# A change to a kernel

A Trainium2 kernel in raw Bass. Each change is traced through the code before it is run; then its result is given, and at the end why.

## The inputs

From the reference program:

~~~python
kernel_name = 'mk_xattn_ffn_d2_seqx_r8_87a907'
~~~

The reference program's inputs, by name, type and shape:

~~~text
x: float32 [16, 128, 128]
ctx_1024: float32 [16, 128, 128]
L0_xattn_Wq: float32 [128, 128]
L0_xattn_bq: float32 [128]
L0_xattn_Wk: float32 [128, 128]
L0_xattn_bk: float32 [128]
L0_xattn_Wv: float32 [128, 128]
L0_xattn_bv: float32 [128]
L0_xattn_Wo: float32 [128, 128]
L0_xattn_bo: float32 [128]
L0_ffn_gate_w: float32 [128, 8]
L0_ffn_gate_b: float32 [8]
L0_ffn_w1: float32 [8, 128, 512]
L0_ffn_b1: float32 [8, 512]
L0_ffn_w2: float32 [8, 512, 128]
L0_ffn_b2: float32 [8, 128]
L0_ffn_ws1: float32 [128, 512]
L0_ffn_bs1: float32 [512]
L0_ffn_ws2: float32 [512, 128]
L0_ffn_bs2: float32 [128]
L1_xattn_Wq: float32 [128, 1024]
L1_xattn_Wk: float32 [128, 1024]
L1_xattn_Wv: float32 [128, 1024]
L1_xattn_Wo: float32 [1024, 128]
L1_xattn_bo: float32 [128]
L1_ffn_Wg: float32 [8, 128]
L1_ffn_W1: float32 [8, 352, 128]
L1_ffn_W2: float32 [8, 352, 128]
L1_ffn_W3: float32 [8, 128, 352]
~~~

## The kernel

This version passes the check below. Parts that the changes do not touch are left out, as marked.

~~~python
from contextlib import ExitStack
import numpy as np
import concourse.bass as bass
from concourse import mybir
F32 = mybir.dt.float32
F32R = mybir.dt.float32r
U32 = mybir.dt.uint32
ALU = mybir.AluOpType
ACT = mybir.ActivationFunctionType
AX_X = mybir.AxisListType.X
B, S, D = 16, 128, 128
TOK = B * S
H = 16
HD0, HD1 = 8, 64
INNER1 = H * HD1
E = 8
HID0, HID1 = 512, 352
E0 = E + 1
EPS = 1e-5
GROUP = 512
NG = TOK // GROUP
BPG = GROUP // S
QUADS = H // 4
UNITS = QUADS * BPG
NU = NG * UNITS
AHEAD = 4
SLOTS = 6
SCALE0 = 1.0 / (D / H) ** 0.5
SCALE1 = HD1 ** -0.5
# ... lines 30 to 34 left out
WCHUNK = WCOLS // 2
RING = 4
LAG = 3
def span(start, size):
    return slice(start, start + size) if isinstance(start, int) else bass.ds(start, size)
def until(eng, sem, value):
    if not isinstance(value, int) or value > 0:
        eng.wait_ge(sem, value)
def group(g):
    return slice(g * GROUP, (g + 1) * GROUP)
def tile(t):
    return slice(t * 128, (t + 1) * 128)
NORMS = [(2 * l + p, g) for l in range(2)
         for p, g in ((0, 0), (0, 1), (0, 2), (1, 0), (0, 3), (1, 1), (1, 2), (1, 3))]
NORM_NO = {item: n for n, item in enumerate(NORMS)}
SPLIT_NO = {item: n for n, item in enumerate(item for item in NORMS if item[0])}
def norm_at(l, n, stage):
    late = {"y_turn": -1, "y_add": 0, "stats": 0, "power": 1, "scale": 2, "turn": 3, "copy": 4,
            "bias": 4, "split": 5}[stage]
    g, u = divmod(n, UNITS)
    at = []
    if g < NG - 1 and u == l + late and n < NU and (l or stage[0] != "y"):
        at.append((2 * l, g + 1))
    if 0 < g < NG and u == 8 - l + late and stage in ("stats", "power", "scale", "turn", "copy", "split"):
        at.append((2 * l + 1, g - 1))
    return at
def side_jobs(layer):
    at = {-1: [("V", b) for b in range(BPG)]}
    for n in range(NU):
        g, u = divmod(n, UNITS)
        at[n] = []
# ... lines 66 to 77 left out
    at[NU] = [("O", BPG * (NG - 1) + b) for b in range(BPG)]
    return at
ROUTES = [(0, 0, B)] + [(1, BPG * g, BPG) for g in range(NG)]
def route_at(l, n):
# ... lines 82 to 84 left out
    if n in (NU, NU + 1):
        return NG - 1, ("rows_turn",) if n == NU else ("rows_copy",)
    if u in (6, 7) and g > 1:
        return g - 1, ("rows_turn",) if u == 6 else ("rows_copy",)
    return g, {12: ("logits",), 13: (0, 1, 2), 14: (3, 4, 5), 15: (6, 7)}.get(u, ()) if g else ()
class Turns:
    def __init__(self, psum, filled, read):
        self.psum, self.filled, self.read = psum, filled, read
        self.order, self.taken = [], 0
    def before(self, job):
        self.order.append(job)
        return len(self.order) - 1
    def upto(self, job):
        assert self.order[self.taken] == job, (self.order[self.taken], job)
        self.taken += 1
        return self.taken
    def done(self, job):
        return self.order.index(job) + 1
def build(nc, a, out):
    gate_rows = nc.dram_tensor("gate_rows", [2, E, TOK], F32, kind="Internal").ap()
    with ExitStack() as ctx:
        def sb(name, shape, dt=F32, stack=ctx):
            return stack.enter_context(nc.sbuf_tensor(name, shape, dt))
        def sem(name):
            return ctx.enter_context(nc.semaphore(name))
        bank = [ctx.enter_context(nc.psum_tensor(f"bank{i}", [128, GROUP], F32)) for i in range(8)]
# ... lines 111 to 113 left out
        xt_hi, xt_lo = sb("xt_hi", [128, TOK], F32R), sb("xt_lo", [128, TOK], F32R)
        ct = sb("ct", [128, TOK])
        ct_hi, ct_lo = sb("ct_hi", [128, TOK], F32R), sb("ct_lo", [128, TOK], F32R)
        y = sb("y", [128, TOK])
        ident = sb("ident", [128, 128])
        zeros = sb("zeros", [128, WCHUNK])
# ... lines 120 to 130 left out
        b2 = sb("b2", [128, E0])
        bo = [sb(f"bo{l}", [128, D]) for l in range(2)]
        b1 = [sb(f"b1_{i}", [128, JOBS0]) for i in range(2)]
        negmax, total, rtotal = [sb(n, [128, SLOTS * 4]) for n in ("negmax", "total", "rtotal")]
# ... lines 135 to 142 stand in the diff
        dve, pool_own = sem("dve"), sem("pool_own")
        ct_split = sem("ct_split")
        norm_in, pow_done, xn_ready = sem("norm_in"), sem("pow_done"), sem("xn_ready")
        xt_ready = sem("xt_ready")
        bank2, bank3, bank6, bank7 = [Turns(bank[i], sem(f"bank{i}_filled"), sem(f"bank{i}_read")) for i in (2, 3, 6, 7)]
        bo_added = sem("bo_added")
        aw_in, aw_split = sem("aw_in"), sem("aw_split")
# ... lines 150 to 153 left out
        def seq(ins):
            dve_n[0] += 1
            ins.then_inc(dve, 1)
            return dve_n[0]
        def norm_stats(v, phase, g):
# ... lines 159 to 161 left out
            elif phase == 2:
                v.wait_ge(bank7.read, bank7.done(("y", 0, g)))
            else:
                last = ("O", phase // 2, (g + 1) * BPG - 1)
                turns = layers[phase // 2][0].side_turns(*last[::2])
                v.wait_ge(turns.read, turns.done(last))
# ... lines 168 to 174 left out
            v.tensor_scalar(veps[:, tiles[0]:tiles[0] + BPG], var, EPS, None, ALU.add).then_inc(norm_in, 1)
# ... lines 176 to 179 left out
        def norm_scale(v, phase, g):
            v.wait_ge(pow_done, NORM_NO[phase, g] + 1)
            for t in range(g * BPG, (g + 1) * BPG):
                ins = v.tensor_scalar(xn[:, tile(t)], x[:, tile(t)], meanvar[:, 2 * t:2 * t + 1],
                                      rstd[:, t:t + 1], ALU.subtract, ALU.mult)
            ins.then_inc(xn_ready, 1)
        def norm_turn(pe, phase, g):
            until(pe, bank6.read, bank6.before(("norm", phase, g)))
            pe.wait_ge(xn_ready, NORM_NO[phase, g] + 1)
            for b in range(BPG):
                ins = pe.transpose(bank[6][:, tile(b)], xn[:, tile(g * BPG + b)], ident[:, :])
            ins.then_inc(bank6.filled, 1)
# ... lines 192 to 235 left out
        def route_vector(v, r, step):
# ... lines 237 to 286 left out
            elif step == 7:
                v.tensor_tensor(combine[:, 0:E * nt], hot[0][:, 0:E * nt], hot[1][:, 0:E * nt],
                                ALU.add).then_inc(combined, 1)
                return
            route_k[0] = k
        def rows_vector(v, r):
            l, t0, nt = ROUTES[r]
            v.wait_ge(bank7.filled, bank7.upto(("rows", r)))
            until(v, stored, 16 * r)
            v.tensor_copy(combine_t[0:E * nt, :], bank[7][0:E * nt, 0:128]).then_inc(bank7.read, 1)
# ... lines 297 to 299 left out
        def route_sync(sp, r):
            l, t0, nt = ROUTES[r]
            sp.wait_ge(bank7.read, bank7.done(("rows", r)))
            rows = gate_rows[l].rearrange("e (t s) -> e t s", t=B)[:, t0:t0 + nt, :]
            src = combine_t[0:E * nt, :]
            sp.dma_start(rows if nt < B else rows.rearrange("e t s -> (e t) s"), src).then_inc(stored, 16)
            sp.wait_ge(stored, 16 * (r + 1))
        class Attention:
            def __init__(self, l, stack):
# ... lines 309 to 311 left out
                self.w_loaded = s("w_loaded")
                self.scored, self.maxed, self.exped = s("scored"), s("maxed"), s("exped")
                self.inverted, self.normed = s("inverted"), s("normed")
# ... lines 315 to 321 stand in the diff
                if l == 0:
                    self.w = {w: b_("w" + w, [128, D]) for w in "kqv"}
                    self.wo = b_("wo", [128, QUADS * D])
                    self.bias = {w: b_("b" + w, [128, 1]) for w in "qk"}
                    self.bq_scaled, self.bv = b_("bq_scaled", [128, 1]), b_("bv", [128, D])
                    self.q = [b_(f"q{i}_", [128, GROUP]) for i in range(2)]
                    self.all_k = [b_(f"all_k{i}_", [128, GROUP]) for i in range(2)]
                    self.k = [b_(f"k{i}_", [128, BPG * 4 * S]) for i in range(2)]
# ... lines 330 to 338 stand in the diff
                self.side_at = side_jobs(l)
                self.out_per = 4 if l == 0 else 2
            def qk_turns(self, block, job):
                return bank3 if block < 2 and job % 2 else bank6
# ... lines 343 to 345 left out
            def qk_at(self, n):
                if self.l == 0:
                    g, u = divmod(n, UNITS)
                    return [(QUADS * (g + 1), u - 5)] if u in (5, 6) and g < NG - 1 else []
                block, job = divmod(n + 9, 4)
                return [(block, job)] if 2 <= block < QUADS * NG else []
        def three(pe, ps, w_hi, w_lo, m_hi, m_lo):
            pe.matmul(ps, w_lo, m_hi, start=True, stop=False)
            pe.matmul(ps, w_hi, m_lo, start=False, stop=False)
            return pe.matmul(ps, w_hi, m_hi, start=False, stop=True)
        def att_tensor(pe, A):
            l = A.l
            def qk_job(block, job):
                g, quad = divmod(block, QUADS)
                m = group(g)
                turns = A.qk_turns(block, job)
                until(pe, turns.read, turns.before(("qk", l, block, job)))
                if l == 0:
                    w = "kq"[job]
                    if w == "k":
                        pe.wait_ge(ct_in[g], 16)
                    else:
                        pe.wait_ge(bank6.read, bank6.done(("norm", 0, g)))
# ... lines 369 to 382 stand in the diff
                side_ps = turns.psum[:, 0:D if name == "O" or l == 0 else 256]
                if name == "V" and l == 0:
                    t = item
                    pe.wait_ge(ct_in[t // BPG], 16)
                    ins = pe.matmul(side_ps, ct[:, t * S:(t + 1) * S], A.w["v"][:, :], start=True, stop=True)
                elif name == "V":
                    g, u = divmod(item, UNITS)
# ... lines 390 to 396 stand in the diff
                    parts = QUADS if l == 0 else 8
                    for i in range(parts):
                        ins = pe.matmul(side_ps, A.ot[:, i * GROUP + b * S:i * GROUP + (b + 1) * S],
                                        A.wo[:, i * D:(i + 1) * D], start=(i == 0), stop=(i == parts - 1))
# ... lines 401 to 407 stand in the diff
                    turns = A.qk_turns(*queries)
                    pe.wait_ge(turns.read, turns.done(("qk", 0) + queries))
                    pe.wait_ge(A.keys_v, block + 1)
                    pe.wait_ge(A.keys_p, block + 1)
# ... lines 412 to 427 stand in the diff
                if n < 2:
                    spare = (bank2, bank3)[n]
                    pe.wait_ge(spare.read, len(spare.order))
                until(pe, A.turned_v if n % 2 else A.turned_a, n // 2)
                for j in range(4):
                    ins = pe.transpose(bank[2 + n % 2][:, j * 128:(j + 1) * 128],
                                       A.p[n % SLOTS][:, j * 128:(j + 1) * 128], ident[:, :])
                ins.then_inc(A.turned, 1)
            def weigh(n):
                block, b = divmod(n, BPG)
                quad = block % QUADS
# ... lines 439 to 441 left out
                ps = bank[4 + chunk % 2]
# ... lines 443 to 445 left out
                turns = A.side_turns("V", v_item)
                pe.wait_ge(turns.read, turns.done(("V", l, v_item)))
                pt = A.pt[n % 2]
                for j in range(4):
                    if l == 0:
                        at = (b * H + 4 * quad + j) * 32
                        ins = pe.matmul(ps[32 * j:32 * j + 32, b * 128:(b + 1) * 128], A.v[:, at:at + 32],
                                        pt[:, j * 128:(j + 1) * 128], start=True, stop=True)
                    else:
                        pair, half = divmod(j, 2)
                        at = b * 256 + j * 64
                        col = pair * 256 + (b % 2) * 128
                        ins = pe.matmul(ps[64 * half:64 * half + 64, col:col + 128],
                                        A.v[block % 2][:, at:at + 64],
                                        pt[:, j * 128:(j + 1) * 128], start=True, stop=True)
                ins.then_inc(A.weighed, 1)
            if l == 0:
# ... lines 463 to 469 stand in the diff
                qk_job(0, job)
                side_job(*values[job])
# ... lines 472 to 482 left out
            if l:
                pe.wait_ge(layers[0][1].y_added, NG * (E0 - 1))
            for n in range(NU + 2):
# ... lines 486 to 491 left out
                if n < NU:
                    for job in A.side_at[n]:
                        if job[0] == "V":
                            side_job(*job)
                if n >= 2:
                    weigh(n - 2)
                for item in norm_at(l, n, "turn"):
                    norm_turn(pe, *item)
                if n < NU:
                    for job in A.side_at[n]:
                        if job[0] == "O":
                            side_job(*job)
                for phase, g in norm_at(l, n, "y_turn"):
                    y_turn(pe, 0, g)
                r, steps = route_at(l, n)
                if "rows_turn" in steps:
                    rows_tensor(pe, r)
# ... lines 509 to 512 left out
        def att_scalar(act, A):
            l = A.l
            def exps(n):
# ... lines 516 to 518 left out
                for j in range(4):
                    col = (n % SLOTS) * 4 + j
                    ins = act.activation(A.p[n % SLOTS][:, j * 128:(j + 1) * 128],
                                         bank[n % 2][:, j * 128:(j + 1) * 128], ACT.Exp,
                                         bias=negmax[:, col:col + 1], scale=1.0, accum_out=total[:, col:col + 1])
                ins.then_inc(A.exped, 1)
            def copy_out(n):
                act.wait_ge(A.turned, n + 1)
                until(act, A.weighed, n - 1)
                act.activation(A.pt[n % 2][:, :], bank[2 + n % 2][:, :], ACT.Copy).then_inc(A.turned_a, 1)
            def qk_copy(block, job):
                quad = block % QUADS
                turns = A.qk_turns(block, job)
                act.wait_ge(turns.filled, turns.upto(("qk", l, block, job)))
                if l == 0:
                    g, w = block // QUADS, "kq"[job]
                    out_, bias, scale = ((A.q, A.bq_scaled, SCALE0) if w == "q" else (A.all_k, A.bias["k"], 1.0))
                    until(act, A.scored, UNITS * (g - 1))
                    act.activation(out_[g % 2][:, :], turns.psum[:, :], ACT.Identity, bias=bias[:, :],
# ... lines 538 to 554 stand in the diff
                act.wait_ge(layers[0][1].h_used, layers[0][1].per * E0)
            for job in range(A.qk_jobs):
                qk_copy(0, job)
            if l:
                act.wait_ge(layers[0][1].y_added, NG * (E0 - 1))
# ... lines 560 to 574 left out
                    copy_out(n - 1)
        def att_pool(p, A):
            l = A.l
# ... lines 578 to 586 stand in the diff
                p.wait_ge(bank6.read, bank6.done(("qk", 0, QUADS * g, 0)))
                until(p, A.scored, BPG * (block - 1))
                kk = A.k[block % 2][:, :].rearrange("p (b h s) -> p b h s", b=BPG, h=4)[:, :, j, :]
                ins = p.tensor_tensor(kk, A.all_k[g % 2][:, :].rearrange("p (b s) -> p b s", b=BPG),
                                      masks[:, 4 * quad + j:4 * quad + j + 1].rearrange("p (b s) -> p b s", b=1)
                                      .to_broadcast([128, BPG, S]), ALU.mult)
                if j == 3:
                    ins.then_inc(A.keys_p, 1)
# ... lines 595 to 599 left out
            for n in range(NU):
# ... lines 601 to 603 left out
                p.tensor_tensor(pr, pr, rtotal[:, s:s + 4].rearrange("p (h o) -> p h o", o=1).to_broadcast([128, 4, 128]),
                                ALU.mult).then_inc(A.normed, 1)
# ... lines 606 to 614 left out
        def att_vector(v, A):
# ... lines 616 to 631 left out
            def out_copy(chunk):
# ... lines 633 to 638 left out
                ps = bank[4 + chunk % 2]
                if l == 0:
                    v.tensor_copy(A.ot[:, c * GROUP:(c + 1) * GROUP], ps[:, :]).then_inc(A.out_copied, 1)
                else:
                    quad, half = divmod(c, 2)
                    o = A.ot[:, 2 * quad * GROUP:(2 * quad + 2) * GROUP].rearrange("p (i s) -> p i s", i=2)
                    v.tensor_copy(o[:, :, half * 256:(half + 1) * 256],
                                  ps[:, :].rearrange("p (i s) -> p i s", i=2)).then_inc(A.out_copied, 1)
            def head_keys(block, j):
                g, quad = divmod(block, QUADS)
                v.wait_ge(bank6.read, bank6.done(("qk", 0, QUADS * g, 0)))
                until(v, A.scored, BPG * (block - 1))
                kk = A.k[block % 2][:, :].rearrange("p (b h s) -> p b h s", b=BPG, h=4)[:, :, j, :]
                ins = v.tensor_scalar(kk, A.all_k[g % 2][:, :].rearrange("p (b s) -> p b s", b=BPG),
                                      masks[:, 4 * quad + j:4 * quad + j + 1], None, ALU.mult)
                if j == 1:
                    ins.then_inc(A.keys_v, 1)
            def side(name, item):
                turns = A.side_turns(name, item)
                v.wait_ge(turns.filled, turns.upto((name, l, item)))
                side_ps = turns.psum[:, 0:D if name == "O" or l == 0 else 256]
                if name == "V" and l == 0:
                    b = item % BPG
                    until(v, A.weighed, UNITS * (item // BPG) - BPG + b + 1 if item >= BPG else 0)
                    if item < BPG:
                        v.wait_ge(A.cleared, 1)
                    vv = A.v[:, b * 512:(b + 1) * 512].rearrange("p (h c) -> p h c", h=H)[:, :, 0:HD0]
                    v.tensor_tensor(vv, side_ps.rearrange("p (h c) -> p h c", h=H),
                                    A.bv[:, :].rearrange("p (h c) -> p h c", h=H), ALU.add).then_inc(turns.read, 1)
                elif name == "V":
                    block, b = divmod(item, BPG)
                    until(v, A.weighed, item - 8 + 1)
                    v.tensor_copy(A.v[block % 2][:, b * 256:(b + 1) * 256], side_ps).then_inc(turns.read, 1)
                else:
                    t = item
# ... lines 674 to 687 stand in the diff
                if 0 < n <= NU:
                    for job in A.side_at[n - 1]:
                        side(*job)
# ... lines 691 to 695 left out
                if 0 in steps:
                    route_vector(v, r, 0)
                if n + 2 < NU:
# ... lines 699 to 704 stand in the diff
                    head_keys(n // 4 + 2, n % 4 - 1)
                if n > 2 and (n - 2) % A.out_per == 0:
                    out_copy((n - 2) // A.out_per - 1)
# ... lines 708 to 719 left out
        class Experts:
            def __init__(self, l, stack):
# ... lines 722 to 732 left out
                b_ = lambda name, shape, dt=F32: sb(name + n, shape, dt, stack)
                self.gate = [b_(f"gate{i}_", [128, TOK]) for i in range(2)]
                self.h = [b_(f"h{i}_", [128, GROUP]) for i in range(RING)]
                self.h_hi = [b_(f"hh{i}_", [128, GROUP], F32R) for i in range(RING)]
# ... lines 737 to 747 stand in the diff
                self.weighted = b_("weighted", [128, GROUP])
                self.w_in, self.rounded, self.raw_split = s("w_in"), s("rounded"), s("raw_split")
                self.gate_in = [s("gate_in_a"), s("gate_in_b")]
# ... lines 751 to 764 left out
        def load_gates(sp, X, s, i):
            until(sp, X.y_read, NG * (s - 1))
            e = s - 1 if X.l == 0 else s
# ... lines 768 to 774 stand in the diff
                for i in range(n):
                    s = 2 * pair + i
                    load_weights(sp, X, s)
                    if X.l == 0:
                        sp.wait_ge(X.hi_done, X.per * (s - 1))
                        sp.dma_start(b1[i][:, :], a["b1"][span(s * 128, 128), :]).then_inc(X.bias_in[i], 16)
# ... lines 781 to 795 stand in the diff
            body((X.n - 1) // 2, 2 - X.n % 2)
        def split_weights(p, X, e, i, chunk, low):
            c = slice(chunk * X.cols // 2, (chunk + 1) * X.cols // 2)
            if not low:
# ... lines 800 to 802 left out
                p.tensor_tensor(w_hi[i][:, c], w_raw[:, c], zeros[:, 0:X.cols // 2], ALU.add).then_inc(X.rounded, 1)
                return
            p.wait_ge(X.rounded, 2 * e + chunk + 1)
            p.tensor_tensor(w_lo[i][:, c], w_raw[:, c], w_hi[i][:, c].bitcast(F32), ALU.subtract).then_inc(X.raw_split, 1)
        def ffn_pool(p, X):
            norm_power(p, 2 * X.l + 1, NG - 1)
            def body(pair, n):
                for i in range(n):
                    for chunk in range(2):
                        for low in range(2):
                            split_weights(p, X, 2 * pair + i, i, chunk, low)
            with p.Fori(1, (X.n - 1) // 2) as pair:
                body(pair, 2)
# ... lines 816 to 831 stand in the diff
                width = X.width(hb)
                m = slice(tg * GROUP, (tg + 1) * GROUP)
                c = slice(hb * 128, hb * 128 + width)
                if j % X.per == 0:
                    pe.wait_ge(X.raw_split, 2 * e + 2)
                if isinstance(e, int) and e == 0 and j == 2 - X.l:
                    for spare in (bank2, bank3):
                        pe.wait_ge(spare.read, len(spare.order))
                if isinstance(e, int) and e == 0 and hb == 0:
                    pe.wait_ge(xt_ready, SPLIT_NO[2 * X.l + 1, tg] + 1)
                if X.l == 0:
                    until(pe, X.hi_done, base + j - 3)
                    three(pe, bank[j % 4][0:width, :], X.w(w_hi, i, "in", c), X.w(w_lo, i, "in", c),
                          xt_hi[:, m], xt_lo[:, m]).then_inc(X.h_ps, 1)
                else:
                    until(pe, X.multiplied, base + j - 1)
                    for k, w in enumerate(("in", "up")):
                        ins = three(pe, bank[2 * (j % 2) + k][0:width, :], X.w(w_hi, i, w, c), X.w(w_lo, i, w, c),
                                    xt_hi[:, m], xt_lo[:, m])
                    ins.then_inc(X.h_ps, 1)
            def outward(j, base, ubase):
                i = (j // X.per) % 2
                tg, hb = divmod(j % X.per, X.nb)
                width = X.width(hb)
                unit = j // X.nb
                ps = bank[4 + unit % 2]
# ... lines 858 to 862 left out
                hi, lo = X.w(w_hi, i, "out", wc, width), X.w(w_lo, i, "out", wc, width)
# ... lines 864 to 866 left out
                pe.matmul(ps[:, :], hi, hh, start=False, stop=(hb == X.nb - 1)).then_inc(X.h_used, 1)
            def body(pair, n):
                e0 = 2 * pair
                base, ubase = X.per * e0, NG * e0
                first, last = isinstance(pair, int) and pair == 0, isinstance(pair, int) and pair > 0
                for j in range(n * X.per):
# ... lines 873 to 875 left out
                    if first and j == 4:
                        norm_turn(pe, 2 * X.l + 1, NG - 1)
                    if first and j == X.logits_at:
# ... lines 879 to 884 stand in the diff
                        norm_turn(pe, 2, 0)
            X.loop(pe, body)
            tail = X.n - 1 if X.n % 2 else X.n - 2
# ... lines 888 to 892 left out
        def ffn_scalar(act, X):
            def body(pair, n):
                e0 = 2 * pair
                base = X.per * e0
                first, last = isinstance(pair, int) and pair == 0, isinstance(pair, int) and pair > 0
# ... lines 898 to 904 stand in the diff
                    e, hb = e0 + j // X.per, j % X.nb
                    width = X.width(hb)
                    r = j % RING
                    act.wait_ge(X.h_ps, base + j + 1)
                    if X.l == 0:
                        bias = b1[j // X.per][:, hb:hb + 1]
                        if j % X.per == 0:
                            act.wait_ge(X.bias_in[j // X.per], pair * 16 + 16)
                        until(act, X.lo_done, base + j - 3)
                        act.activation(X.h[r][:, :], bank[r][:, :], ACT.Gelu, bias=bias).then_inc(X.acted, 1)
                        until(act, X.h_used, base + j - 3)
                        act.activation(X.h_hi[r][:, :], bank[r][:, :], ACT.Gelu, bias=bias).then_inc(X.hi_done, 1)
                        continue
                    until(act, X.multiplied, base + j - 3)
                    act.activation(X.act[r][0:width, :], bank[2 * (j % 2)][0:width, :], ACT.Silu).then_inc(X.acted, 1)
                    if not (isinstance(e0, int) and e0 == 0 and j == 0):
                        high(base, j - 1)
            def high(base, j):
# ... lines 923 to 925 left out
                act.activation(X.h_hi[r][0:width, :], X.h[r][0:width, :], ACT.Copy).then_inc(X.hi_done, 1)
# ... lines 927 to 929 left out
        def ffn_vector(v, X):
            norm_stats(v, 2 * X.l + 1, NG - 1)
            def low(base, j):
# ... lines 933 to 935 left out
                v.tensor_tensor(X.h_lo[r][0:width, :], X.h[r][0:width, :], X.h_hi[r][0:width, :].bitcast(F32),
                                ALU.subtract).then_inc(X.lo_done, 1)
            def gather(p, j):
                e0, base, ubase = 2 * p, 2 * X.per * p, 2 * NG * p
                unit = j // X.nb
                tg = unit % NG
# ... lines 942 to 944 left out
                v.wait_ge(X.h_used, base + j + 1)
                ps = bank[4 + unit % 2]
                if isinstance(e, int) and e == 0:
                    if X.l == 0:
                        v.tensor_scalar(y[:, m], ps[:, :], b2[:, 0:1], None, ALU.add).then_inc(X.y_read, 1)
                    else:
# ... lines 951 to 958 stand in the diff
                    v.scalar_tensor_tensor(out=X.weighted[:, :], in0=ps[:, :], scalar=b2[:, span(e, 1)], in1=gate,
                                           op0=ALU.add, op1=ALU.mult).then_inc(X.y_read, 1)
                else:
                    v.tensor_tensor(X.weighted[:, :], ps[:, :], gate, ALU.mult).then_inc(X.y_read, 1)
                v.wait_ge(X.y_read, ubase + unit + 1)
                v.tensor_tensor(y[:, m], y[:, m], X.weighted[:, :], ALU.add).then_inc(X.y_added, 1)
            def body(p, n):
                base = 2 * X.per * p
                zero, last = isinstance(p, int) and p == 0, isinstance(p, int) and p > 0
                for j in range(n * X.per):
# ... lines 969 to 972 left out
                    if zero:
                        for step in X.steps_at.get(j, ()):
                            route_vector(v, X.route, step)
                    if zero and j == X.rows_at + 1:
# ... lines 977 to 982 stand in the diff
                        norm_stats(v, 2, 0)
                    if last and X.l == 0 and j == X.turn_at[0] + 4:
# ... lines 985 to 989 left out
                    else:
# ... lines 991 to 993 left out
                        v.tensor_tensor(X.h[r][0:width, :], bank[2 * (j % 2) + 1][0:width, :], X.act[r][0:width, :],
                                        ALU.mult).then_inc(X.multiplied, 1)
                        if not (zero and j == 0):
                            low(base, j - 1)
                    done = j - LAG - 1
# ... lines 999 to 1011 left out
        layers = []
# ... lines 1013 to 1025 left out
        block = ctx.enter_context(nc.Block())
        @block.tensor
        def _(pe):
# ... lines 1029 to 1085 left out
        def _(p):
# ... lines 1087 to 1095 left out
        def _(v):
# ... lines 1097 to 1106 left out
def kernel(**inputs):
# ... lines 1108 to 1110 left out
    rows = np.arange(128)
# ... lines 1112 to 1119 left out
    arrays = {
# ... lines 1121 to 1132 left out
        "gw0": f["L0_ffn_gate_w"], "gb": f["L0_ffn_gate_b"].reshape(1, E),
        "w_0": np.concatenate([np.concatenate([f["L0_ffn_ws1"][None], f["L0_ffn_w1"]]).reshape(E0 * 128, HID0),
                               chunks(np.concatenate([f["L0_ffn_ws2"][None], f["L0_ffn_w2"]]), HID0)], axis=1),
# ... lines 1136 to 1142 stand in the diff
                               f["L1_ffn_W2"].transpose(0, 2, 1).reshape(E * 128, HID1),
                               chunks(f["L1_ffn_W3"].transpose(0, 2, 1), JOBS1 * 128)], axis=1),
    }
# ... lines 1146 to 1155 left out
~~~

## The check

Each version is built for the chip and then run in the instruction-level simulator with its race detector on. The run must end, and the outputs must be finite and agree with the reference within bounds. A version can fail by a data race, a semaphore race, a deadlock, NaN or inf, wrong values, a read of memory that it has not written, or a refusal by the build. The simulator fills memory that was never written with NaN and refuses most reads of bytes that still belong to an earlier tile.

## Change 1, to the kernel above

~~~diff
--- before.py
+++ after.py
@@ -135,8 +135,8 @@
         w_raw = sb("w_raw", [128, WCOLS])
         w_hi = [sb(f"w_hi{i}", [128, WCOLS], F32R) for i in range(2)]
         w_lo = [sb(f"w_lo{i}", [128, WCOLS], F32R) for i in range(2)]
-        aw_hi = {w: sb("aw_hi_" + w, [128, INNER1], F32R) for w in "qkv"}
-        aw_lo = {w: sb("aw_lo_" + w, [128, INNER1], F32R) for w in "qkv"}
+        wkq_hi, wkq_lo = sb("wkq_hi", [128, H * D], F32R), sb("wkq_lo", [128, H * D], F32R)
+        wv_hi, wv_lo = sb("wv_hi", [128, INNER1], F32R), sb("wv_lo", [128, INNER1], F32R)
         wo1 = sb("wo1", [128, 8 * D])
         x_in, ct_in = [sem(f"x_in{g}") for g in range(NG)], [sem(f"ct_in{g}") for g in range(NG)]
         const_in, late_in, wo1_in = sem("const_in"), sem("late_in"), sem("wo1_in")
@@ -315,7 +315,7 @@
                 self.turned, self.turned_a, self.turned_v = s("turned"), s("turned_a"), s("turned_v")
                 self.weighed, self.out_copied = s("weighed"), s("out_copied")
                 self.cleared = s("cleared")
-                self.keys_v, self.keys_p = s("keys_v"), s("keys_p")
+                self.keys_v, self.keys_p, self.keys_high = s("keys_v"), s("keys_p"), s("keys_high")
                 b_ = lambda name, shape, dt=F32: sb(name + n, shape, dt, stack)
                 self.p = [b_(f"p{i}_", [128, 512]) for i in range(SLOTS)]
                 self.pt = [b_(f"pt{i}_", [128, 512]) for i in range(2)]
@@ -330,9 +330,9 @@
                     self.v = b_("v", [128, BPG * H * 32])
                     self.ot = b_("ot", [128, QUADS * GROUP])
                 else:
-                    self.hi, self.lo, self.wo = aw_hi, aw_lo, wo1
-                    self.q = [b_(f"q{i}_", [128, 2 * GROUP]) for i in range(2)]
-                    self.k = [b_(f"k{i}_", [128, 2 * BPG * 2 * S]) for i in range(2)]
+                    self.wo = wo1
+                    self.k_hi = [b_(f"k_hi{i}_", [128, BPG * 4 * S], F32R) for i in range(2)]
+                    self.k_lo = [b_(f"k_lo{i}_", [128, BPG * 4 * S], F32R) for i in range(2)]
                     self.v = [b_(f"v{i}_", [128, BPG * 256]) for i in range(2)]
                     self.ot = b_("ot", [128, 8 * GROUP])
                 self.qk_jobs = 2 if l == 0 else 4
@@ -369,14 +369,10 @@
                     pe.matmul(turns.psum[:, :], A.w[w][:, :], (xt if w == "q" else ct)[:, m],
                               start=True, stop=True).then_inc(turns.filled, 1)
                     return
-                w, at = "qk"[job // 2], (2 * quad + job % 2) * 128
-                hi, lo = (xt_hi, xt_lo) if w == "q" else (ct_hi, ct_lo)
-                if w == "q":
-                    pe.wait_ge(xt_ready, SPLIT_NO[2, g] + 1)
-                else:
-                    pe.wait_ge(ct_split, g + 1)
-                three(pe, turns.psum[:, :], A.hi[w][:, at:at + 128], A.lo[w][:, at:at + 128],
-                      hi[:, m], lo[:, m]).then_inc(turns.filled, 1)
+                at = slice((4 * quad + job) * D, (4 * quad + job + 1) * D)
+                pe.wait_ge(ct_split, g + 1)
+                three(pe, turns.psum[:, :], wkq_hi[:, at], wkq_lo[:, at],
+                      ct_hi[:, m], ct_lo[:, m]).then_inc(turns.filled, 1)
             def side_job(name, item):
                 turns = A.side_turns(name, item)
                 until(pe, turns.read, turns.before((name, l, item)))
@@ -390,7 +386,7 @@
                     quad, b = divmod(u, BPG)
                     t = g * BPG + b
                     c, w = slice(t * S, (t + 1) * S), slice(quad * 256, (quad + 1) * 256)
-                    ins = three(pe, side_ps, ct_hi[:, c], ct_lo[:, c], A.hi["v"][:, w], A.lo["v"][:, w])
+                    ins = three(pe, side_ps, ct_hi[:, c], ct_lo[:, c], wv_hi[:, w], wv_lo[:, w])
                 else:
                     g, b = divmod(item, BPG)
                     pe.wait_ge(A.out_copied, (g + 1) * UNITS // A.out_per - (1 if l and b < 2 else 0))
@@ -401,7 +397,7 @@
                 ins.then_inc(turns.filled, 1)
             def score(n):
                 block, b = divmod(n, BPG)
-                q, k = A.q[(block // QUADS if l == 0 else block) % 2], A.k[block % 2]
+                g = block // QUADS
                 ps = bank[n % 2]
                 if l == 0:
                     queries = block - block % QUADS, 1
@@ -412,16 +408,14 @@
                 else:
                     turns = A.qk_turns(block, 3)
                     pe.wait_ge(turns.read, turns.done(("qk", l, block, 3)))
+                    pe.wait_ge(xt_ready, SPLIT_NO[2, g] + 1)
                 until(pe, A.exped, n - 1)
-                if l == 0:
-                    ins = pe.matmul(ps[:, :], q[:, b * S:(b + 1) * S], k[:, b * 512:(b + 1) * 512],
-                                    start=True, stop=True)
+                keys = slice(b * 512, (b + 1) * 512)
+                if l == 0:
+                    ins = pe.matmul(ps[:, :], A.q[g % 2][:, tile(b)], A.k[block % 2][:, keys], start=True, stop=True)
                 else:
-                    for pair in range(2):
-                        at = (pair * BPG + b) * 256
-                        ins = pe.matmul(ps[:, pair * 256:(pair + 1) * 256],
-                                        q[:, pair * GROUP + b * S:pair * GROUP + (b + 1) * S],
-                                        k[:, at:at + 256], start=True, stop=True)
+                    t, k_hi, k_lo = tile(g * BPG + b), A.k_hi[block % 2], A.k_lo[block % 2]
+                    ins = three(pe, ps[:, :], xt_hi[:, t], xt_lo[:, t], k_hi[:, keys], k_lo[:, keys])
                 ins.then_inc(A.scored, 1)
             def turn(n):
                 pe.wait_ge(A.normed, n + 1)
@@ -463,7 +457,8 @@
                 pe.wait_ge(A.w_loaded, 16 * A.n_loads)
             else:
                 pe.wait_ge(wo1_in, 16)
-                pe.wait_ge(aw_split, 6)
+                pe.wait_ge(aw_split, 2)
+                pe.wait_ge(bank7.read, bank7.done(("heads", H // 2 - 1)))
                 pe.wait_ge(layers[0][1].hi_done, layers[0][1].per * E0)
             values = A.side_at[-1]
             for job in range(A.qk_jobs):
@@ -538,17 +533,9 @@
                                    scale=scale).then_inc(turns.read, 1)
                     return
                 until(act, A.scored, BPG * (block - 1))
-                pair = job % 2
-                if job < 2:
-                    act.activation(A.q[block % 2][:, pair * GROUP:(pair + 1) * GROUP], turns.psum[:, :], ACT.Copy,
-                                   scale=SCALE1).then_inc(turns.read, 1)
-                    return
-                k = A.k[block % 2][:, pair * 1024:(pair + 1) * 1024].rearrange("p (b h s) -> p b h s", b=BPG, h=2)
-                ps = turns.psum[:, :].rearrange("p (b s) -> p b s", b=BPG)
-                if block < 2:
-                    act.wait_ge(A.cleared, 1 + block)
-                act.activation(k[0:64, :, 0, :], ps[0:64], ACT.Copy)
-                act.activation(k[64:128, :, 1, :], ps[64:128], ACT.Copy).then_inc(turns.read, 1)
+                hi = A.k_hi[block % 2][:, :].rearrange("p (b h s) -> p b h s", b=BPG, h=4)[:, :, job, :]
+                act.activation(hi, turns.psum[:, :].rearrange("p (b s) -> p b s", b=BPG), ACT.Copy
+                               ).then_inc(A.keys_high, 1)
             if l == 0:
                 act.wait_ge(A.cleared, 2)
             else:
@@ -578,9 +565,6 @@
             if l == 0:
                 p.memset(A.v[:, :], 0.0).then_inc(A.cleared, 1)
             else:
-                p.wait_ge(layers[0][1].h_used, layers[0][1].per * E0)
-                for i in range(2):
-                    p.memset(A.k[i][:, :], 0.0).then_inc(A.cleared, 1)
                 add_bias(p, 2, 0)
             def head_keys(block, j):
                 g, quad = divmod(block, QUADS)
@@ -674,14 +658,26 @@
                     xs = x[:, t * D:(t + 1) * D]
                     v.wait_ge(bo_added, NG * l + t // BPG + 1)
                     v.tensor_tensor(xs, side_ps, xs, ALU.add).then_inc(turns.read, 1)
+            def keys_low(block, job):
+                turns = A.qk_turns(block, job)
+                v.wait_ge(A.keys_high, 4 * block + job + 1)
+                part = lambda buf: buf[:, :].rearrange("p (b h s) -> p b h s", b=BPG, h=4)[:, :, job, :]
+                v.tensor_tensor(part(A.k_lo[block % 2]), turns.psum[:, :].rearrange("p (b s) -> p b s", b=BPG),
+                                part(A.k_hi[block % 2]).bitcast(F32), ALU.subtract).then_inc(turns.read, 1)
             if l == 0:
                 for block in range(2):
                     for j in range(2):
                         head_keys(block, j)
-            for job in A.side_at[-1]:
+            for i, job in enumerate(A.side_at[-1]):
+                if l:
+                    keys_low(0, i)
                 side(*job)
             for n in range(4):
                 row_max(n)
+                if l and n >= 1:
+                    keys_low(1, n - 1)
+            if l:
+                keys_low(1, 3)
             for n in range(2):
                 invert(n)
             for n in range(NU + 3):
@@ -699,6 +695,9 @@
                     invert(n + 2)
                 if n <= NU and n and (n - 1) % 2:
                     copy_out(n - 1)
+                if l and n <= NU:
+                    for job in A.qk_at(n - 1):
+                        keys_low(*job)
                 if n + 4 < NU:
                     row_max(n + 4)
                 if l == 0 and n % 4 in (1, 2) and n // 4 + 2 < QUADS * NG:
@@ -737,11 +736,11 @@
                 self.h_lo = [b_(f"hl{i}_", [128, GROUP], F32R) for i in range(RING)]
                 self.act = [b_(f"act{i}_", [128, GROUP]) for i in range(RING)] if l else None
                 if l == 0:
-                    self.aw_raw = {w: b_("aw_raw_" + w, [128, INNER1]) for w in "qkv"}
+                    self.aw_raw = {w: b_("aw_raw_" + w, [128, INNER1]) for w in "vqk"}
                 self.bias_in = [s("bias_in_a"), s("bias_in_b")]
                 self.route = 0 if l == 0 else NG
-                self.logits_at, self.rows_at = (7, 13) if l == 0 else (6, 10)
-                self.steps_at = ({8: (0, 1), 9: (2, 3), 11: (4, 5), 12: (6, 7)} if l == 0 else
+                self.logits_at, self.rows_at = (6, 12) if l == 0 else (6, 10)
+                self.steps_at = ({7: (0, 1), 8: (2, 3), 10: (4, 5), 11: (6, 7)} if l == 0 else
                                  {7: (0, 1, 2), 8: (3, 4, 5), 9: (6, 7)})
                 last = self.per if l else 0
                 self.turn_at = [last + self.nb * (g + 1) + LAG + 1 for g in range(1 if l == 0 else 2)]
@@ -768,7 +767,7 @@
             row = gate_rows[X.l, span(e, 1), :] if not isinstance(e, int) else gate_rows[X.l, e:e + 1, :]
             sp.dma_start(X.gate[i][:, :], row.to_broadcast([128, TOK])).then_inc(X.gate_in[i], 16)
         def load_gates_part(sp, X, g):
-            sp.dma_start(X.gate[0][:, group(g)], gate_rows[1, 0:1, group(g)].to_broadcast([128, GROUP])
+            sp.dma_start(X.gate[1 - X.l][:, group(g)], gate_rows[X.l, 0:1, group(g)].to_broadcast([128, GROUP])
                          ).then_inc(X.gate_part_in[g], 16)
         def ffn_sync(sp, X):
             def body(pair, n):
@@ -781,15 +780,17 @@
                     load_gates(sp, X, s, i)
             if X.l == 0:
                 route_sync(sp, 0)
+                for g in range(NG):
+                    load_gates_part(sp, X, g)
             else:
                 for g in range(NG - 1):
                     load_gates_part(sp, X, g)
                 route_sync(sp, NG)
                 load_gates_part(sp, X, NG - 1)
-            load_gates(sp, X, 1, 1)
+                load_gates(sp, X, 1, 1)
             if X.l == 0:
                 sp.dma_start(wo1[:, :], a["wo1"]).then_inc(wo1_in, 16)
-                for w in "qkv":
+                for w in "vqk":
                     sp.dma_start(X.aw_raw[w][:, :], a[f"w{w}1"]).then_inc(aw_in, 16)
             with sp.Fori(1, (X.n - 1) // 2) as p:
                 body(p, 2)
@@ -816,16 +817,27 @@
             body((X.n - 1) // 2, 2 - X.n % 2)
             if X.l == 0:
                 p.wait_ge(aw_in, 48)
-                k = 0
-                for w in "kqv":
-                    for c in (slice(0, 512), slice(512, 1024)):
-                        k += 1
-                        p.tensor_tensor(aw_hi[w][:, c], X.aw_raw[w][:, c], zeros[:, 0:512], ALU.add
-                                        ).then_inc(pool_own, 1)
-                        p.wait_ge(pool_own, k + 1)
-                        p.tensor_tensor(aw_lo[w][:, c], X.aw_raw[w][:, c], aw_hi[w][:, c].bitcast(F32),
-                                        ALU.subtract).then_inc(aw_split, 1)
+                for i in range(2):
+                    c = slice(512 * i, 512 * (i + 1))
+                    p.tensor_tensor(wv_hi[:, c], X.aw_raw["v"][:, c], zeros[:, 0:512], ALU.add).then_inc(pool_own, 1)
+                    p.wait_ge(pool_own, i + 2)
+                    p.tensor_tensor(wv_lo[:, c], X.aw_raw["v"][:, c], wv_hi[:, c].bitcast(F32),
+                                    ALU.subtract).then_inc(aw_split, 1)
                 norm_power(p, 2, 0)
+        def head_weights_tensor(pe, X, i):
+            pe.wait_ge(aw_in, 48)
+            until(pe, bank7.read, bank7.before(("heads", i)))
+            for k in range(2):
+                rows, c = slice(64 * k, 64 * (k + 1)), tile(i)
+                ins = pe.matmul(bank[7][:, tile(k)], X.aw_raw["k"][rows, c], X.aw_raw["q"][rows, c], start=True, stop=True)
+            ins.then_inc(bank7.filled, 1)
+        def head_weights_vector(v, i):
+            c = slice(256 * i, 256 * (i + 1))
+            v.wait_ge(bank7.filled, bank7.upto(("heads", i)))
+            k = seq(v.tensor_scalar(wkq_hi[:, c], bank[7][:, 0:256], SCALE1, None, ALU.mult))
+            v.wait_ge(dve, k)
+            v.scalar_tensor_tensor(out=wkq_lo[:, c], in0=bank[7][:, 0:256], scalar=SCALE1, in1=wkq_hi[:, c].bitcast(F32),
+                                   op0=ALU.mult, op1=ALU.subtract).then_inc(bank7.read, 1)
         def ffn_tensor(pe, X):
             def hidden(e, i, j, base):
                 tg, hb = divmod(j % X.per, X.nb)
@@ -879,6 +891,8 @@
                         logits_tensor(pe, X.route)
                     if first and j == X.rows_at:
                         rows_tensor(pe, X.route)
+                    if last and X.l == 0 and j < H // 2:
+                        head_weights_tensor(pe, X, j)
                     if last and j in X.turn_at:
                         y_turn(pe, X.l, X.turn_at.index(j))
                     if last and X.l == 0 and j == X.turn_at[0] + 5:
@@ -898,7 +912,7 @@
                 for j in range(n * X.per):
                     if first and j == 5:
                         norm_copy(act, 2 * X.l + 1, NG - 1)
-                    if X.l == 0 and first and j == 11:
+                    if X.l == 0 and first and j == 10:
                         route_scalar(act)
                     if X.l == 0 and last and j == X.turn_at[0] + 6:
                         norm_copy(act, 2, 0)
@@ -951,8 +965,10 @@
                         v.wait_ge(X.gate_part_in[tg], 16)
                         v.tensor_tensor(y[:, m], ps[:, :], X.gate[0][:, m], ALU.mult).then_inc(X.y_read, 1)
                     return
-                if tg == 0:
-                    v.wait_ge(X.gate_in[i], 16 * (p + i))
+                if X.l == 0 and isinstance(e, int) and e == 1:
+                    v.wait_ge(X.gate_part_in[tg], 16)
+                elif tg == 0:
+                    v.wait_ge(X.gate_in[i], 16 * (p + i * X.l))
                 gate = X.gate[i][:, m]
                 until(v, X.y_added, ubase + unit - NG)
                 if X.l == 0:
@@ -977,6 +993,8 @@
                         rows_vector(v, X.route)
                     if zero and X.l == 0 and j in (18, 22, 26, 30):
                         split_context(v, (j - 18) // 4)
+                    if last and X.l == 0 and 1 <= j <= H // 2:
+                        head_weights_vector(v, j - 1)
                     if last and j - 1 in X.turn_at:
                         y_add(v, X.l, X.turn_at.index(j - 1))
                     if last and X.l == 0 and j == X.turn_at[0] + 1:
@@ -1136,7 +1154,9 @@
         "b1": np.concatenate([f["L0_ffn_bs1"][None], f["L0_ffn_b1"]]).reshape(E0, JOBS0, 128).transpose(0, 2, 1)
                 .reshape(E0 * 128, JOBS0),
         "b2": np.concatenate([f["L0_ffn_bs2"][None], f["L0_ffn_b2"]]).T,
-        "wq1": f["L1_xattn_Wq"], "wk1": f["L1_xattn_Wk"], "wv1": f["L1_xattn_Wv"],
+        "wq1": f["L1_xattn_Wq"].T.reshape(H // 2, 128, D).transpose(1, 0, 2).reshape(128, -1),
+        "wk1": f["L1_xattn_Wk"].T.reshape(H // 2, 128, D).transpose(1, 0, 2).reshape(128, -1),
+        "wv1": f["L1_xattn_Wv"],
         "wo1": f["L1_xattn_Wo"].reshape(8, 128, D).transpose(1, 0, 2).reshape(128, 8 * D),
         "gw1": f["L1_ffn_Wg"].T,
         "w_1": np.concatenate([f["L1_ffn_W1"].transpose(0, 2, 1).reshape(E * 128, HID1),
~~~

### Trace

1. The diff, in order.
- `aw_hi/aw_lo` give way to `wkq_hi/lo` [128, 2048] and `wv_hi/lo` [128, 1024].
- New semaphore `keys_high`. Layer 1 loses `q`, and `k` becomes `k_hi/k_lo` (F32R).
- `qk_job`, `side_job`, `score`: four jobs per block from `wkq`; scores multiply `xt_hi/lo` by the keys.
- PE prologue waits `aw_split` 2 and the bank7 read of `("heads", 7)`.
- ScalarE writes `k_hi`; the k memsets go; VectorE gains `keys_low`.
- Layer 0 routing moves one job earlier; its first gates arrive in four parts in `gate[1]`.
- Pool splits only wv. New `head_weights_tensor/vector` on bank 7, called in layer 0's last body.
- `wq1` and `wk1` host layouts change.

2. Shared space: before, 6 × 4 KiB = 24 KiB. After, 2 × 8 + 2 × 4 = 24 KiB. Layer 1 attention goes from q 8 + k 16 KiB to 32 KiB, a growth of 8 KiB. Parts of the allocations are left out, so no exact total can be formed. The printed large buffers come to roughly 124 KiB shared and 72 KiB for this stack, under the usable 208 KiB.

3. Is the algebra right? `aw_raw["k"][r, 128i+d]` = Wk[d, 128i+r], and q likewise. The matmul over 64 rows gives out[m, n] = sum Wk[m, r]·Wq[n, r] for head 2i+k, in bank columns 128k. VectorE writes columns 256i to 256i+255, so head h stands at 128h. `qk_job` reads `(4 * quad + job) * D`. Its product with ct gives keys [n, s], and xt times that is the score. SCALE1 enters once, in both hi and lo. The values hold.

4. Gates: layer 0 has X.n = 9, with bodies p = 0, 1..3, 4. Expert slot 1 waits `gate_part_in[tg]` 16 each, filled from row 0, which is s − 1 = 0. For p = 1, i = 1 the wait is 16·1 and one `gate_in[1]` load has been made; at p = 3 it is 48 after three. `gate_in[0]` waits 16p, up to 64 at p = 4. Layer 1 keeps its early load and 16(p + 1). The definition of `gate_part_in` is left out.

5. Routing shift: logits 7→6, vector steps 8, 9, 11, 12→7, 8, 10, 11, ScalarE 11→10, rows 13→12. `norm_turn` is at 4 and `norm_copy` at 5, both before logits at 6. ScalarE reaches 10 after job 9, which needs `h_used` 6, that is outward(5), already issued around PE job 8. VectorE waits for step 4 at its job 10. No cycle shows.

6. Bank 7 order in the last body: PE heads 0..7 at j = 0..7, then y_turn at turn_at = 0 + 4 + 3 + 1 = 8. VectorE takes heads at j = 1..8 and y_add at 9. `upto` sees the same order. Heads i waits until the previous read count has arrived, so PE and VectorE do not meet in the bank. `wkq_lo` has one PSUM tensor and one SBUF tensor, legal; the `wkq_hi` it reads is fenced by `seq` and `v.wait_ge(dve, k)`.

7. Inside one heads job, what orders the two matmuls?
`rows, c = slice(64 * k, 64 * (k + 1)), tile(i)` and `pe.matmul(bank[7][:, tile(k)], X.aw_raw["k"][rows, c], X.aw_raw["q"][rows, c], ...)`.
For k = 0 both operands start at SBUF partition 0 with K = 64; for k = 1 they start at partition 64 with K = 64. The page "TensorE: Matmul & The Clock Gate" of the Trainium skill says the row tile follows the operands' start partition, and that matmuls in distinct row groups run concurrently, starting about 4 ns apart. So these are row tiles (0) and (64). Both outputs are partitions 0..127 of bank 7, columns 0..127 and 128..255: all four quadrants of one bank.
Does issue order save it? The Trainium skill's page "PSUM — Partial Sum Buffer" says different row tiles may not access one PSUM bank at the same time, that software must synchronise them, and that such a pair raises a collision even at different columns. Only the second matmul carries `then_inc(bank7.filled, 1)`; no wait lies between k = 0 and k = 1. In-order completion does not prevent overlap. Nothing printed closes this.

8. Do other matmuls already do that? `weigh` in layer 0 writes ps[32j:32j+32] with K = 128, which are column tiles; layer 1 uses 64-column halves with K = 128, also column tiles. FFN widths of 96 start at row 0, overlapping row groups. The heads pair is the first with disjoint row tiles in one bank.

9. Key split: ScalarE waits `scored` BPG·(block − 1); block 2 waits 4, so block 0's scores are finished before `k_hi[0]` is rewritten. VectorE waits `keys_high` 4·block + job + 1: 9 for (2, 0), 64 for (15, 3). It reads the PSUM bank after ScalarE is done and only then releases it. PE waits for job 3's read; jobs 0..2 precede it on the strict FIFO of VectorE. All four heads write all 128 partitions, so the removed memsets leave no unwritten bytes.

10. Vector order in the prologue: row_max(0), row_max(1), keys_low(1, 0), and so on. PE's matching lines 472 to 482 are left out; an interleaving of score(n) with job (1, n) would satisfy it. The loop uses `qk_at(n - 1)`, giving (2, 0) at n = 0 and (2, 1) at n = 1.

11. Weights: `aw_in` 48 means all three DMAs have landed, waited by PE and Pool. Pool waits `pool_own` 2, then 3, after one earlier increment, matching the removed k + 1 with k = 1. PE waits `aw_split` 2 and heads 7 before layer 1 reads them. `xt_hi` is guarded by the new `xt_ready` wait in `score`.

12. Weighing: arithmetic, counts and turns hold in the printed lines. The fault is step 7's pair: every one of the eight heads jobs issues two matmuls from row tiles 0 and 64 into bank 7 with no wait between. It is expected to be reported as a PSUM bank conflict in layer 0's last expert body. The remaining doubt is whether the detector models row tiles; otherwise the numbers would come out right.

Verdict before the run: it fails with a data race (chance of passing: 30 in 100).

### Result

The version failed with a data race.

~~~text
PsumBankConflict: PSUM bank conflict (core 0): PE WRITE(bank7) and the earlier PE WRITE(bank7) both use PSUM bank 7, partitions 0-31, and nothing orders them: the earlier instruction is PE instruction #1479 and engine PE is only synchronized with PE instructions through #1457. PSUM collision: two Tensor Engine matmuls from different row tiles (stationary operands at SBUF partitions 0 and 64, tiling mode 64x128) write the same PSUM bank quadrant (partitions 0-127 and 0-127) without ordering. The PE array runs different row tiles of one tiling mode concurrently; on trn2 this is NRT error 1004 (PSUM_COLLISION) at 4 or more fp32 columns per matmul and silently wrong sums at 1-2 columns.
Prior Instruction I-2082 :  PE Matmult wait:S[bank7_read]>=30 out=[dt.float32@bank7_set:[[512, 128], [1, 128]]] in=[dt.float32@aw_raw_q_x0_set:[[1024, 64], [1, 128]], dt.float32@aw_raw_k_x0_set:[[1024, 64], [1, 128]]] start_tensor_calc=True stop_tensor_calc=True tile_size=(64, 128) tile_position=(0, 0) 
Current Instruction I-2083 :  PE Matmult out=[dt.float32@bank7_set+128:[[512, 128], [1, 128]]] in=[dt.float32@aw_raw_q_x0_set+65536:[[1024, 64], [1, 128]], dt.float32@aw_raw_k_x0_set+65536:[[1024, 64], [1, 128]]] start_tensor_calc=True stop_tensor_calc=True tile_size=(64, 128) tile_position=(64, 0)  update:S[bank7_filled]++1
~~~

## Trying a fix

Step 7 found this fault. I-2082 and I-2083 are `head_weights_tensor`'s k = 0 and k = 1, at partitions 0 and 64, both writing bank 7. PE was synchronised only through #1457, short of #1479. The second matmul must wait for the first to complete.

~~~diff
--- before.py
+++ after.py
@@ -143,4 +143,5 @@
         dve, pool_own = sem("dve"), sem("pool_own")
         ct_split = sem("ct_split")
+        head_half = sem("head_half")
         norm_in, pow_done, xn_ready = sem("norm_in"), sem("pow_done"), sem("xn_ready")
         xt_ready = sem("xt_ready")
@@ -830,4 +831,7 @@
             for k in range(2):
                 rows, c = slice(64 * k, 64 * (k + 1)), tile(i)
+                if k == 1:
+                    ins.then_inc(head_half, 1)
+                    pe.wait_ge(head_half, i + 1)
                 ins = pe.matmul(bank[7][:, tile(k)], X.aw_raw["k"][rows, c], X.aw_raw["q"][rows, c], start=True, stop=True)
             ins.then_inc(bank7.filled, 1)
~~~

The first matmul's completion raises `head_half` to i + 1 before the second is issued, so the two row tiles no longer overlap. The next heads job and `y_turn` already wait for `bank7.read`, and the `filled` count is unchanged. The costs are one semaphore and a self-wait that cannot form a cycle. The larger risk is layer 1, which the first failure hid: buffer reuse, the key split across two engines, and the left-out lines around `qk_job`. Chance of passing: 82 in 100.

The patched version deadlocked.

~~~text
DeadlockException: Deadlock detected!
simulate(): machine quiescent with 18 timeline(s) still parked — deadlock:
  core 0 I-10146: parked on SemWait { wait: SyncWait { sync_type: semaphore, id: 125, ant_name: Some("bank7_filled"), wait_mode: sem_ge_imm, wait_value: Some(67), wait_reg: None }, receive_overhead_ns: 11 }
  core 0 I-2982: parked on SemWait { wait: SyncWait { sync_type: semaphore, id: 124, ant_name: Some("bank6_read"), wait_mode: sem_ge_imm, wait_value: Some(43), wait_reg: None }, receive_overhead_ns: 12 }
  core 0 I-5428: parked on SemWait { wait: SyncWait { sync_type: semaphore, id: 126, ant_name: Some("bank7_read"), wait_mode: sem_ge_imm, wait_value: Some(92), wait_reg: None }, receive_overhead_ns: 0 }
[cut]
~~~

### A second try, on top of the first

The bank 7 collision is gone; a deadlock it hid now shows. PE's I-2982 waits for `bank6_read` 43. Counting the printed jobs: 11 of layer 0's attention, five norms up to (2, 0), four of blocks 0 and 1, norm (2, 1) and likely 22 of `qk_at` give 43 before norm (2, 2), at n = 20. That `norm_turn` needs `keys_low` for `qk_at(20)`. VectorE runs it in iteration 21, behind `side` for `side_at[20]`, while PE issues an "O" only after `norm_turn`. So I-10146, likely that `side`, waits for `bank7_filled` 67; `bank7_read` 92 is downstream. The change moved this release from ScalarE behind VectorE's `side`. `keys_low` must precede it; moving PE's "O" would disturb bank 7's order.

~~~diff
--- before.py
+++ after.py
@@ -683,4 +683,7 @@
                 invert(n)
             for n in range(NU + 3):
+                if l and n <= NU:
+                    for key_job in A.qk_at(n - 1):
+                        keys_low(*key_job)
                 if 0 < n <= NU:
                     for job in A.side_at[n - 1]:
@@ -697,7 +700,4 @@
                 if n <= NU and n and (n - 1) % 2:
                     copy_out(n - 1)
-                if l and n <= NU:
-                    for job in A.qk_at(n - 1):
-                        keys_low(*job)
                 if n + 4 < NU:
                     row_max(n + 4)
~~~

VectorE now releases bank 6 before it waits for the "O" that PE issues behind `norm_turn`, which opens the cycle at every such iteration. No count changes. `keys_low` still waits for `keys_high`; before the change the same `norm_turn` waited directly for ScalarE's copy, so that copy likely needs nothing VectorE does after `side`. The risk lies in ScalarE's left-out loop and in later layer 1 code, not yet run. Chance of passing: 83 in 100.

The patched version passed the check.

The first run confirms that the wait on `head_half` removes the collision; the second confirms that both patches together pass, though the patched version was not run on a chip. Both faults are cured. Given up is the overlap of the two matmuls in a heads job. That `norm_turn` at n = 20 closed the cycle rests on left-out lines. "moving PE's "O" would disturb bank 7's order" is false: `norm_turn` uses bank 6.

## Why change 1 failed

First fault: the Trainium skill's PSUM page says that different row tiles may not write one bank at the same time, and disjoint columns do not help. It measured error 1004 at 4 or more fp32 columns; here there are 128. A chip would be harmed (not run). Before the change Pool split the raw weights, and no printed matmul contracted over only 64 rows.

Second fault: when an engine releases a buffer only after waiting for a later product of the engine that needs the buffer, neither can go on. The semaphore waits themselves form the cycle. Before the change ScalarE's `qk_copy` raised `turns.read` for bank 6, so the release did not stand behind VectorE's `side` for `side_at[20]`.

The trace in hindsight. The forecast before the first run was right, and step 7 decided it. Step 12 is false in part: "arithmetic, counts and turns hold in the printed lines" passes over the order of `norm_turn` and "O" on PE against `side` and `keys_low` on VectorE. Steps 9 and 10 looked at those releases and did not weigh that order. Step 12's "otherwise the numbers would come out right" is false as well: with the collision removed, the version deadlocked. The first failure stopped the run before layer 1 and hid the deadlock.

Steps 2, 4, 5, 6, 8, 10 and 11 rested partly on left-out lines: the shared total of 124 KiB, the definition of `gate_part_in`, where `outward` is issued, the value of `X.nb`, the matmuls of the unprinted PE code, PE lines 472 to 482, and the one earlier `pool_own` increment. The result settles step 12's doubt: the detector does model row tiles. The patched version passes.

To carry over. When a change adds matmuls of one tiling mode that slice the contraction rows at different start partitions, such as 0 and 64, check that no two of them write the same PSUM bank quadrant without a wait or an explicit drain between, even at disjoint columns. When it moves a buffer's release to another engine, check that nothing this engine waits for first is issued behind a wait for that release.
